# A change to a kernel

A Trainium2 kernel in Tile for eight cores. Each change is traced through the code before it is run; then its result is given, and at the end why.

## The inputs

From the reference program:

~~~python
kernel_name = 'mk_conv_preact_d1_conv_nhwc256_de0d3d'
~~~

The reference program's inputs, by name, type and shape, before any split over the cores:

~~~text
x: bfloat16 [4, 64, 64, 256]
L0_conv_coarse: bfloat16 [4, 32, 32, 256]
L0_conv_attend_w: bfloat16 [256, 256]
L0_conv_select_w: bfloat16 [256, 256]
L0_conv_offset_w: bfloat16 [512, 512]
L0_conv_om_w: bfloat16 [3, 3, 512, 216]
L0_conv_om_b: bfloat16 [216]
L0_conv_dcn_w: bfloat16 [3, 3, 256, 256]
L0_conv_dcn_b: bfloat16 [256]
~~~

## The kernel

This version passes the check below. Parts that the changes do not touch are left out, as marked.

~~~python
from contextlib import ExitStack
import ml_dtypes
import numpy as np
import concourse.bass as bass
import concourse.tile as tile
from concourse import mybir
from concourse.libnrt import (
    PhysicalAddress,
    get_dma_mask_from_physical,
    logical_to_physical_core_id,
)
BF = mybir.dt.bfloat16
F32 = mybir.dt.float32
U16 = mybir.dt.uint16
ALU = mybir.AluOpType
ACTF = mybir.ActivationFunctionType
PSUM = bass.MemoryType.PSUM
SP = mybir.EngineType.SP
POOL = mybir.EngineType.Pool
H = W = 64
C = 256
NG, NK = 8, 9
GK = NG * NK
HALF_ROWS = 32
TROWS, TCOLS = 50, 42
REACH = 8
WROWS = 24
WIN = WROWS * TCOLS
IDX_MAX = 22 * TCOLS + 40
MAGIC = 12582912.0
NBLK = 8
OMS = 216 // 8
UPC = 6 * 64 + 6 * 32
def input_shard_spec():
    b = ("core_a", "core_b")
    return {
        "x": (b, None, None, None),
        "L0_conv_coarse": (b, None, None, None),
        "L0_conv_om_w": (None, None, None, ("core_a", "core_b", "hbm")),
    }
def _consts():
    bf = ml_dtypes.bfloat16
    p = np.arange(128)
    eye = np.eye(128, dtype=np.float32)
    perm = (p[:, None] == ((p % 8) * 16 + p // 8)[None, :]).astype(np.float32)
    mats = np.concatenate([eye, -TCOLS * perm, -perm], axis=1).astype(bf)
    hx = np.zeros((32, 64), np.float32)
    for u in range(64):
        i = u // 2
        o = i - 1 if u % 2 == 0 else i + 1
        hx[i, u] += 0.75
        hx[min(max(o, 0), 31), u] += 0.25
    def up_matrix(shift, lo, hi, first):
        m = np.zeros((4, 32, 6, 64), np.float32)
        n = np.zeros((4, 32, 6, 32), np.float32)
        for j in range(6):
# ... lines 57 to 59 left out
            i = u // 2
            o = i - 1 if u % 2 == 0 else i + 1
            if lo == 0:
                o = min(max(o, 0), 31)
            for row, wt in ((i, 0.75), (o, 0.25)):
                m[row - first, :, j, :] += wt * hx
                n[row - first, :, j, :] += wt * np.eye(32, dtype=np.float32)
        return np.concatenate([m.reshape(128, 384), n.reshape(128, 192)], axis=1)
    mid = up_matrix(1 + 2 * 8, -100, 200, 8)
    ups = np.zeros((2, 2, 128, UPC), np.float32)
    ups[0, 0] = up_matrix(-3, 0, 64, 0)
    ups[1, 0] = mid
# ... lines 72 to 75 left out
    tab = np.zeros((2, 128, 20), np.float32)
    for h in range(2):
        for q in range(8):
            tab[h, :, q] = 32 * h + 4 * q + p // 32 + 1
        for s in range(2):
            tab[h, :, 8 + s] = 32 * s + p % 32 + 1
        tab[h, :, 10] = h
        tab[h, :, 11] = 1 - h
        ky = np.minimum(p // 8, 8) // 3 - 1
        for blk in range(8):
            rb, s = blk // 2, blk % 2
            start = 32 * h + 8 * rb + ky - REACH
            colbase = -1 if s == 0 else 23
            tab[h, :, 12 + blk] = IDX_MAX - ((63 - start) * TCOLS + 63 - colbase)
    grp = (p[:, None] // 8 == p[None, :] // 8).astype(np.float32) / (8.0 * H * W)
    kc = np.zeros((1, 216), np.float32)
    for ch in range(144):
        k = (ch // 2) % 9
        kc[0, ch] = (k // 3 - 1) if ch % 2 == 0 else (k % 3 - 1)
    hup = np.zeros((4, 32, 3, 2, 4, 32), np.float32)
    for kx in range(3):
# ... lines 97 to 103 left out
    for r in range(8):
        pair[r, :, r // 2 * 2 : r // 2 * 2 + 2] = 1.0
    return mats, ups, tab, grp, kc.astype(bf), pair, hup.reshape(128, 768).astype(bf)
def kernel(tc, ins, outs):
    nc = tc.nc
    V, A, P, T, S = nc.vector, nc.scalar, nc.gpsimd, nc.tensor, nc.sync
    x, coarse = ins["x"], ins["L0_conv_coarse"]
    out = outs[0]
    mats_np, ups_np, tab_np, grp_np, kc_np, pair_np, hup_np = _consts()
    mats_d = nc.inline_tensor(mats_np, name="c_mats")
    ups_d = nc.inline_tensor(ups_np, name="c_ups")
    tab_d = nc.inline_tensor(tab_np, name="c_tab")
    grp_d = nc.inline_tensor(grp_np, name="c_grp")
    pair_d = nc.inline_tensor(pair_np, name="c_pair")
    hup_d = nc.inline_tensor(hup_np, name="c_hup")
    kc_d = nc.inline_tensor(kc_np, name="c_kc")
    group = [list(range(8))]
    recv = nc.dram_tensor("recv", [4, H, W, C], BF, kind="Internal")
    iscr = [nc.dram_tensor(f"iscr{b}", [GK, 16, 32], U16, kind="Internal") for b in range(NBLK)]
    spid = S.partition_id()
    h = S.snap(spid % 2)
    with ExitStack() as top:
        const = top.enter_context(tc.tile_pool(name="const", bufs=1))
        wk = top.enter_context(tc.tile_pool(name="wk", bufs=1))
        wp3 = top.enter_context(tc.tile_pool(name="wp3", bufs=1))
        psp = top.enter_context(tc.tile_pool(name="psp", bufs=1, space=PSUM))
        mats = const.tile([128, 384], BF, name="mats")
        ident, mrow, mcol = mats[:, 0:128], mats[:, 128:256], mats[:, 256:384]
        tab = const.tile([128, 20], F32, name="tab")
        brow = const.tile([128, 216], BF, name="brow")
        ones = const.tile([128, 128], BF, name="ones")
        dcnb = const.tile([128, 2], BF, name="dcnb")
        sel = const.tile([128, 2, C], BF, name="sel")
        tabs = [
            const.tile([128, TROWS, TCOLS, 2], BF, name="tabL"),
            const.tile([128, TROWS, TCOLS, 2], BF, name="tabR"),
        ]
        Wf = const.tile([128, 2, 8, 2 * 9 * OMS], BF, name="Wf")
        Wd = const.tile([128, 9, 2, C], BF, name="Wd")
        xs = const.tile([128, 3, 2, 2, 34, 32], BF, name="xs")
        cv = const.tile([128, 2, 34, 32], BF, name="cv")
        zs = const.tile([128, 8, 8, 3, OMS], BF, name="zs")
        hup = const.tile([128, 3, 2, 128], BF, name="hup")
        fcx = const.tile([128, 16, C], BF, name="fcx")
        small = const.tile([128, 64], F32, name="small")
        def bank(name="ps"):
            return psp.tile([128, 512], F32, name=name, tag="ps", bufs=3)
        def zquad(q, later=None):
            for half in range(2):
                z = bank("z")
                n = 0
                for c in range(2):
                    for ky in range(3):
                        l = cv[:, c, 4 * q + ky : 4 * q + ky + 4, :].rearrange("p r c -> p (r c)")
                        w0 = (c * 9 + 3 * ky) * OMS
                        T.matmul(
                            z[:, 0 : 12 * OMS],
                            l,
                            Wf[:, 1, 4 * half : 4 * half + 4, w0 : w0 + 3 * OMS],
                            start=n == 0,
                            stop=n == 5,
                        )
                        n += 1
                if later is None:
                    zstore(q, half, z)
                else:
                    zlate.append((q, half, z))
        def zstore(q, half, z):
            A.copy(zs[:, q, 4 * half : 4 * half + 4].rearrange("p r k m -> p (r k m)"), z[:, 0 : 12 * OMS])
        zlate = []
        def conv_tile(b, t, om):
            rb, s = b // 2, b % 2
            o = om[:, t, 0:216]
            T.matmul(o, ones[:], brow[:], start=True, stop=False)
            for kx in range(3):
                T.matmul(o, hup[:, kx, s, :], zs[:, 2 * rb + t, :, kx, :], start=False, stop=False)
            for kt in range(2):
                for k in range(9):
                    r = 8 * rb + 4 * t + k // 3
                    l = xs[:, k % 3, kt, s, r : r + 4, :].rearrange("p r c -> p (r c)")
                    w0 = (kt * 9 + k) * OMS
                    T.matmul(o, l, Wf[:, 0, :, w0 : w0 + OMS], start=False, stop=kt == 1 and k == 8)
        def new_om():
            return psp.tile([128, 2, 256], F32, name="om", tag="om", bufs=2)
        class Prep:
            def __init__(self, b, om):
                self.b, self.om = b, om
            def coords(self):
                b, om = self.b, self.om
                rb, s = b // 2, b % 2
                u = wk.tile([128, 2, GK, 2], F32, name="u")
                uv = u[:].rearrange("p t (k g) y -> p t k g y", g=NG)
                for t in range(2):
                    q = om[:, t, 0:144].rearrange("p (g k y) -> p k g y", k=NK, y=2)
                    A.activation(uv[:, t, :, :, 0], q[:, :, :, 0], ACTF.Relu, bias=tab[:, 2 * rb + t : 2 * rb + t + 1])
                    A.activation(uv[:, t, :, :, 1], q[:, :, :, 1], ACTF.Relu, bias=tab[:, 8 + s : 9 + s])
                self.v = wk.tile([128, 2, GK, 2], F32, name="v")
                A.activation(self.v[:], u[:], ACTF.Relu, bias=small[:, 32:33], scale=-1.0)
                self.m = wk.tile([128, 2, GK], BF, name="m")
                A.activation(
                    self.m[:].rearrange("p t (k g) -> p t k g", g=NG),
                    om[:, :, 144:216].rearrange("p t (g k) -> p t k g", k=NK),
                    ACTF.Sigmoid,
                )
            def round(self):
                r = wk.tile([128, 2, GK, 2], F32, name="r")
                V.tensor_scalar(r[:], self.v[:], -0.5, MAGIC, ALU.add, ALU.add)
                self.nn = wk.tile([128, 2, 2, GK], BF, name="nn")
                A.activation(
                    self.nn[:].rearrange("p t y e -> p t e y"), r[:], ACTF.Identity, bias=small[:, 33:34]
                )
            def index(self):
                b, nn = self.b, self.nn
                ip = bank("ip")
                for t in range(2):
                    o = ip[0:GK, 0:256].rearrange("p (l h) -> p l h", h=16)[:, :, 8 * t : 8 * t + 8]
                    T.matmul(o, nn[:, t, 0], mrow, start=True, stop=False)
                    T.matmul(o, nn[:, t, 1], mcol, start=False, stop=True)
                sidx = wk.tile([GK, 16, 16], F32, name="sidx")
                A.activation(
                    sidx[:],
                    ip[0:GK, 0:256].rearrange("p (l h) -> p l h", h=16),
                    ACTF.Relu,
                    bias=tab[0:GK, 12 + b : 13 + b],
                    scale=-1.0,
                )
                self.ixt = wk.tile([GK, 16, 2, 16], U16, name="ixt")
                for y in range(2):
                    A.activation(
                        self.ixt[:, :, y], sidx[:], ACTF.Relu, bias=small[0:GK, 35 + y : 36 + y], scale=-1.0
                    )
            def index_store(self):
                S.dma_start(out=iscr[self.b][:], in_=self.ixt[:].rearrange("e l y i -> e l (y i)"))
            def index_direct(self, lo, hi):
                if lo == 0:
                    self.ix = wk.tile([128, NK, 32], U16, name="ix", bufs=2)
                for k in range(lo, hi):
                    S.dma_start(
                        out=self.ix[:, k, :], in_=self.ixt[NG * k : NG * k + NG].rearrange("g l y i -> g l (y i)")
                    )
            def index_load(self):
                b = self.b
                self.ix = wk.tile([128, NK, 32], U16, name="ix", bufs=2)
                S.dma_start(out=self.ix[:], in_=iscr[b][:].rearrange("(k g) l i -> (g l) k i", g=NG))
            def frac(self):
                self.fr = wk.tile([128, 2, 2, GK], BF, name="fr")
                nv = self.nn[:].rearrange("p t y e -> p t e y")
                V.tensor_tensor(self.fr[:].rearrange("p t y e -> p t e y"), self.v[:], nv, ALU.subtract)
            def wy0(self):
                self.wy = wk.tile([128, 2, 2, GK], BF, name="wy")
                V.tensor_tensor(self.wy[:, :, 0], self.m[:], self.fr[:, :, 0], ALU.mult)
            def wy1(self):
                V.tensor_tensor(self.wy[:, :, 1], self.m[:], self.wy[:, :, 0], ALU.subtract)
            def w40(self):
                self.w4 = wk.tile([128, 2, 2, 2, GK], BF, name="w4")
                fx = self.fr[:, :, 1].unsqueeze(2).broadcast_to([128, 2, 2, GK])
                V.tensor_tensor(self.w4[:, :, 0], self.wy[:], fx, ALU.mult)
            def w41(self):
                V.tensor_tensor(self.w4[:, :, 1], self.wy[:], self.w4[:, :, 0], ALU.subtract)
            def weights(self):
                self.frac()
                self.wy0()
                self.wy1()
                self.w40()
                self.w41()
            def weights_t(self, both=False):
                self.wT = wk.tile([GK, 2, 512, 2], BF, name="wT", bufs=2)
                for y in range(2):
                    wp = bank("wp")
                    for xx in range(2):
                        for t in range(2):
                            o = wp[0:GK].rearrange("p (n x) -> p n x", x=2)[:, 128 * t : 128 * t + 128, xx]
                            T.matmul(o, self.w4[:, t, xx, y], ident, start=True, stop=True)
                    (V.tensor_copy if both and y else A.copy)(
                        self.wT[:, y], wp[0:GK].unsqueeze(2).broadcast_to([GK, 512, 2])
                    )
        def load_x(b):
            for t in range(2):
                r = 8 * (b // 2) + 4 * t
                S.dma_start(
                    out=fcx[:, 2 * b + t, :],
                    in_=x[0, bass.ds(h * 32 + r, 4), 32 * (b % 2) : 32 * (b % 2) + 32, :],
                )
        preps = {}
        w3s = {}
        def load_w(j):
            b, k3 = j // 3, j % 3
            if b >= NBLK:
                return
            w3 = w3s[j] = wp3.tile([128, 3, 2048], BF, name="w3", bufs=3)
            wT = preps[b].wT
            for kk in range(3):
                k = 3 * k3 + kk
                S.dma_start(
                    out=w3[:, kk],
                    in_=wT[NG * k : NG * k + NG]
                    .rearrange("g y n d -> g (y n d)")
                    .unsqueeze(1)
                    .broadcast_to([NG, 16, 2048]),
                )
        with ExitStack() as st:
            sp = st.enter_context(tc.tile_pool(name="start", bufs=1))
            attw = sp.tile([128, 2, C], BF, name="attw")
            offx = sp.tile([128, 2, 512], BF, name="offx")
            offc = sp.tile([128, 2, 512], BF, name="offc")
            omw = sp.tile([128, 9, 4 * OMS], BF, name="omw")
            wmine = sp.tile([128, 2, 2 * 9 * OMS], BF, name="wmine")
            selT = sp.tile([128, 2, C], BF, name="selT")
            AT = sp.tile([128, 4, 512], BF, name="AT")
            grp = sp.tile([128, 128], F32, name="grp")
            dg = sp.tile([128, 2, 128], F32, name="dg")
            mfb = sp.tile([128, 2], BF, name="mfb")
            part = sp.tile([128, 4], F32, name="part")
            parts = sp.tile([128, 8, 4], F32, name="parts")
            picked = sp.tile([128, 4, 8], F32, name="picked")
            pair = sp.tile([128, 8], F32, name="pair")
            xo = sp.tile([128, 16, 258], BF, name="xo")
            xh = sp.tile([128, C], BF, name="xh")
            xT = sp.tile([128, 2, 34, W], BF, name="xT")
            sp.tile([128, 4600], BF, name="pad")
            cg = sp.tile([128, 9, C], BF, name="cg")
            ups = sp.tile([128, 3, UPC], BF, name="ups")
            manual = tc.manual_schedule(
                engines={mybir.EngineType.PE, mybir.EngineType.DVE, SP, mybir.EngineType.Activation, POOL}
            )
            st.enter_context(manual)
            V.memset(ones[:], 1.0)
            V.memset(brow[:], 0.0)
            V.memset(small[:, 32:33], 65.0)
            V.memset(small[:, 33:34], -MAGIC)
            V.memset(small[:, 22:24], -0.5)
            V.memset(small[:, 35:36], float(IDX_MAX))
            V.memset(small[:, 36:37], float(IDX_MAX + TCOLS))
            V.memset(xo[:, :, 0:1], 1.0)
            V.memset(xo[:, :, 257:258], 1.0)
            P.memset(xs[:, 0, :, 0, :, 0:1], 0.0)
            P.memset(xs[:, 2, :, 1, :, 31:32], 0.0)
            P.memset(tabs[0][:, :, 0, :], 0.0)
            P.memset(tabs[1][:, :, 41, :], 0.0)
            apid = A.partition_id()
            ha = A.snap(apid % 2)
            offw = ins["L0_conv_offset_w"]
            base = [(11, 0), (14, 0), (16, 1), (16, 4), (16, 7), (16, 10), (15, 13), (12, 16), (9, 19)]
            def load_coarse(g):
                mul, off = base[g]
                S.dma_start(
                    out=cg[:, g, :],
                    in_=coarse[0, bass.ds(h * mul + off, 4), :, :].rearrange("r w c -> (r w) c"),
                )
            S.dma_start(out=sel[:], in_=ins["L0_conv_select_w"].rearrange("(t p) f -> p t f", p=128))
# ... lines 354 to 356 left out
            S.dma_start(out=offc[:], in_=offw[256:512, :].rearrange("(p t) f -> p t f", t=2))
            A.dma_start(out=ups[:], in_=ups_d[bass.ds(ha, 1), :, :].rearrange("o p (v n) -> (o p) v n", v=3))
            A.activation(small[:, 34:35], small[:, 32:33], ACTF.Sigmoid)
            load_coarse(1)
            load_coarse(2)
# ... lines 362 to 366 left out
            A.dma_start(out=attw[:], in_=ins["L0_conv_attend_w"].rearrange("(t p) f -> p t f", p=128))
            A.dma_start(out=tab[:], in_=tab_d[bass.ds(ha, 1), :, :].rearrange("o p c -> (o p) c"))
            A.dma_start(out=hup[:], in_=hup_d[:, :].rearrange("p (k s c) -> p k s c", k=3, s=2))
            A.dma_start(out=pair[:], in_=pair_d[bass.ds(apid, 1), :, :].rearrange("o p c -> (o p) c"))
# ... lines 371 to 385 left out
            with tc.collective(replica_groups=group, shared_outs=[Wf[:], parts[:]], sems=3) as wcc:
# ... lines 387 to 415 left out
                def table(g):
                    v = {1: 1, 6: 2}.get(g, 0)
                    nr = 6 if g < 8 else 2
                    r0 = 6 * g
                    msk = tab[:, 10:11] if g == 0 else tab[:, 11:12] if g >= 7 else None
                    for c in range(2):
                        ps = bank()
                        T.matmul(ps[:, 0 : nr * 64], cg[:, g, c:C:2], ups[:, v, 0 : nr * 64], start=True, stop=True)
                        psv = ps[:, 0 : nr * 64].rearrange("p (r w) -> p r w", w=W)
                        o = tabs[0][:, r0 : r0 + nr, 1:42, c]
                        i = psv[:, :, 0:41]
                        if msk is None:
                            A.copy(o, i)
                        else:
                            A.activation(o, i, ACTF.Copy, scale=msk)
                        o = tabs[1][:, r0 : r0 + nr, 0:41, c]
                        i = psv[:, :, 23:64]
                        if msk is None:
                            V.tensor_copy(o, i)
                        else:
                            V.tensor_scalar(o, i, msk, None, ALU.mult)
                def vertical(g):
                    v = {1: 1, 6: 2}.get(g, 0)
                    r0 = 6 * g - 8
                    lo = max(-r0, 0)
                    ps = bank()
                    for c in range(2):
                        T.matmul(ps[:, 192 * c : 192 * c + 192], cg[:, g, c:C:2], ups[:, v, 384:UPC], start=True, stop=True)
                    (A.copy if g % 2 else V.tensor_copy)(
                        cv[:, :, r0 + lo : r0 + 6, :],
                        ps[:, 0:384].rearrange("p (t r w) -> p t r w", t=2, w=32)[:, :, lo:6, :],
                    )
                vertical(1)
                vertical(2)
                gram = [psp.tile([128, 512], F32, name=f"gram{c}", tag="dp", bufs=2) for c in range(2)]
                def stats(t, i, first, last):
                    T.matmul(gram[0][:, 0:129], t[:, i, 1:129], t[:, i, 0:129], start=first, stop=last)
                    T.matmul(gram[1][:, 0:129], t[:, i, 129:257], t[:, i, 129:258], start=first, stop=last)
# ... lines 454 to 485 left out
            for half in (1, 0):
                wcc.wait_inc(wcc.sems[half], 16, acquire=[Wf[:, half]])
            wcc.wait_inc(wcc.sems[2], 16, acquire=[parts[:]])
            table(0)
            om0, om1 = new_om(), new_om()
# ... lines 491 to 499 left out
            pst = psp.tile([128, 2, C], F32, name="pst", tag="f", bufs=1).rearrange("p t c -> p (t c)")
# ... lines 501 to 518 left out
            def normalized(s, lo, hi, engs):
                for c in range(2):
                    for kx in (1, 0, 2):
                        a = 32 * s + kx - 1
                        a0, a1 = max(a, 0), min(a + 32, 64)
                        o = xs[:, kx, c, s, lo:hi, a0 - a : a1 - a]
                        i = xT[:, c, lo:hi, a0:a1]
                        if engs[c] is A:
                            A.activation(o, i, ACTF.Identity, bias=nb[:, c : c + 1], scale=sc[:, c : c + 1])
                        else:
                            engs[c].tensor_scalar(o, i, sc[:, c : c + 1], nb[:, c : c + 1], ALU.mult, ALU.add)
                if lo == 0 or hi == 34:
                    row, msk = (0, 10) if lo == 0 else (33, 11)
                    hv = xs[:, :, :, s, row, :].rearrange("p a b w -> p (a b) w")
                    engs[1 if engs[1] is P else 0].tensor_scalar(hv, hv, tab[:, msk : msk + 1], None, ALU.mult)
            normalized(0, 0, 10, (V, A))
            for q in zlate:
                zstore(*q)
            table(1)
            conv_tile(0, 0, om0)
            table(2)
            table(3)
            conv_tile(0, 1, om0)
            table(4)
            normalized(1, 0, 10, (V, V))
# ... lines 544 to 548 left out
            normalized(0, 10, 34, (V, P))
            p0.coords()
            p0.round()
            conv_tile(1, 0, om1)
            p0.index()
            p0.index_direct(0, 3)
            p0.weights()
            p0.weights_t(True)
            load_w(0)
            p0.index_direct(3, 9)
            load_w(1)
            load_w(2)
            table(5)
            table(6)
            conv_tile(1, 1, om1)
            normalized(1, 10, 34, (V, P))
            V.tensor_copy(small[:, 24:26], dcnb[:])
            p1.coords()
            table(7)
            table(8)
            for g in (3, 4, 5, 6):
                vertical(g)
            p1.round()
            p1.index()
            p1.index_store()
            p1.index_load()
            zquad(2)
        with ExitStack() as st:
            gp = st.enter_context(tc.tile_pool(name="gp", bufs=1, reuse_waits="tile"))
            def gather(b, k3):
                rb, s = b // 2, b % 2
                words = tabs[s][:].rearrange("p r c e -> p (r c e)").bitcast(F32)
                g3 = gp.tile([128, 3, 2048], BF, name="g3", bufs=3)
                for kk in range(3):
                    k = 3 * k3 + kk
                    r0 = (8 * rb + k // 3) * TCOLS
                    P.indirect_copy(
                        g3[:, kk].bitcast(F32).rearrange("p (n e) -> p n e", e=2),
                        words[:, r0 : r0 + WIN].rearrange("p (n e) -> p n e", e=2),
                        preps[b].ix[:, k, :],
                        True,
                    )
                return g3
            def blend_taps(g3, w3):
                s3 = gp.tile([128, 3, 1024], BF, name="s3", bufs=3)
                for kk in range(3):
                    V.tensor_tensor(g3[:, kk], g3[:, kk], w3[:, kk], ALU.mult)
                    V.tensor_tensor(s3[:, kk], g3[:, kk, 0:1024], g3[:, kk, 1024:2048], ALU.add)
                return s3
            def blend(g3, w3, xsum, between=None, between2=None):
                V.tensor_tensor(g3[:], g3[:], w3[:], ALU.mult)
                if between:
                    between()
                s3 = gp.tile([128, 3, 1024], BF, name="s3", bufs=3)
                if xsum:
                    V.tensor_tensor(g3[:, :, 0:1024], g3[:, :, 0:1024], g3[:, :, 1024:2048], ALU.add)
                    if between2:
                        between2()
                    gv = g3[:, :, 0:1024].rearrange("p k (n x e) -> p k n x e", x=2, e=2)
                    o = s3[:, :, 0:512].rearrange("p k (n e) -> p k n e", e=2)
                    V.tensor_tensor(o, gv[:, :, :, 0], gv[:, :, :, 1], ALU.add)
                else:
                    V.tensor_tensor(s3[:], g3[:, :, 0:1024], g3[:, :, 1024:2048], ALU.add)
                return s3
            def dcn(dp, s3, k3, xsum):
                n = 1 if xsum else 2
                for kk in range(3):
                    for e in range(2):
                        for half in range(2):
                            for xx in range(n):
                                T.matmul(
                                    dp[:, half, :],
                                    Wd[:, 3 * k3 + kk, e, half * 128 : half * 128 + 128],
                                    s3[:, kk, 2 * xx + e : 512 * n : 2 * n],
                                    start=(k3 + kk + e + half + xx == 0),
                                    stop=(k3 == 2 and kk == 2 and e == 1 and half == 1 and xx == n - 1),
                                )
            def base(b):
                rb, s = b // 2, b % 2
                f = psp.tile([128, 2, C], F32, name="f", tag="f", bufs=1)
                for t in range(2):
                    r = 8 * rb + 4 * t + 1
                    for c in range(2):
                        l = xs[:, 1, c, s, r : r + 4, :].rearrange("p r c -> p (r c)")
                        T.matmul(f[:, t], l, sel[:, c, :], start=t + c == 0, stop=False)
                    T.matmul(f[:, t], ident, fcx[:, 2 * b + t, :], start=False, stop=False)
                return f
            def finish(b, f, rr):
                for t in range(2):
                    for half in range(2):
                        T.matmul(
                            f[:, t, half * 128 : half * 128 + 128],
                            rr[:, half, 128 * t : 128 * t + 128],
                            ident,
                            start=False,
                            stop=t + half == 2,
                        )
                A.copy(fcx[:, 2 * b : 2 * b + 2], f[:])
            def rect(bi, h0, b):
                rb, s = b // 2, b % 2
                return recv[
                    bi, 32 * h0 + 8 * rb : 32 * h0 + 8 * rb + 8, 32 * s : 32 * s + 32, :
                ].rearrange("(t r) w c -> r w t c", t=2)
            def rows_of(dram, b):
                rb, s = b // 2, b % 2
                return dram[:].rearrange("b (h r) w c -> (b h) r w c", h=2)[1:8, 8 * rb : 8 * rb + 8, 32 * s : 32 * s + 32, :]
            def send(cc, j, blocks, late=()):
                for arm in tc.SwitchCoreId([POOL], n=128):
                    me = arm.logical % 8
                    root = arm.logical - me
                    if me == 0:
                        if j == 0:
                            cc.wait_entry_barrier(synchronizes=[recv[:]])
                        total = sum(
                            bin(get_dma_mask_from_physical(logical_to_physical_core_id(root + q), arm.pa.phys)).count("1")
                            for q in range(1, 8)
                        )
                        if blocks:
                            cc.wait_inc(cc.sems[j], total * len(blocks), acquire=[rows_of(recv, b) for b in blocks])
                        for b in late:
                            P.dma_start(out=rows_of(out, b), in_=rows_of(recv, b))
                        continue
                    phys = logical_to_physical_core_id(root)
                    pa = PhysicalAddress.from_phys(phys)
                    mask = get_dma_mask_from_physical(arm.pa.phys, phys)
                    for b in blocks:
                        cc.remote_dma(
                            rect(me // 2, me % 2, b),
                            fcx[:, 2 * b : 2 * b + 2, :],
                            remote_sem=cc.sems[j],
                            pid=pa.pnc,
                            routing_id=pa.rid,
                            dma_engine_mask=mask,
                        )
                for b in blocks:
                    for t in range(2):
                        r = 8 * (b // 2) + 4 * t
                        S.dma_start(out=out[0, r : r + 4, 32 * (b % 2) : 32 * (b % 2) + 32, :], in_=fcx[:, 2 * b + t, :])
            sends = {b: ([b - 1], [b - 2] if b > 1 else []) for b in range(1, 7)}
            sends[7] = ([6], [5, 6])
            engines = {mybir.EngineType.PE, mybir.EngineType.DVE, SP, mybir.EngineType.Activation, POOL}
            with tc.collective(replica_groups=group, shared_outs=[recv[:]], sems=8) as cc:
                with tc.manual_schedule(engines=engines):
                    om = new_om()
                    conv_tile(2, 0, om)
                    zquad(3)
                    last = None
                    load_x(0)
                    nsent = 0
                    for b in range(NBLK):
                        dp = psp.tile([128, 2, C], F32, name="dp", tag="dp", bufs=2)
                        nxt = None
                        prv = preps.get(b + 1)
                        xsum = (False, b < NBLK - 2, False)
                        if b + 2 < NBLK:
                            conv_tile(b + 2, 1, om)
                            nxt = preps[b + 2] = Prep(b + 2, om)
                            nxt.coords()
                        g3 = gather(b, 0)
                        if b == 0:
                            s3 = blend_taps(g3, w3s[0])
                            p1.frac()
                            p1.wy0()
                            p1.wy1()
                            p1.w40()
                        else:
                            s3 = blend(g3, w3s[3 * b], xsum[0], prv.w40 if prv else None)
                        if b + 1 < NBLK:
                            load_x(b + 1)
                        if prv:
                            prv.w41()
                        if last:
                            finish(*last)
                        if prv:
                            prv.weights_t()
                        load_w(3 * b + 3)
                        dcn(dp, s3, 0, xsum[0])
                        g3 = gather(b, 1)
                        s3 = blend(g3, w3s[3 * b + 1], xsum[1], None, nxt.round if nxt else None)
                        load_w(3 * b + 4)
                        dcn(dp, s3, 1, xsum[1])
                        if b + 4 < 8:
                            zquad(b + 4)
                        if nxt:
                            nxt.index()
                            nxt.index_store()
                        if b + 3 < NBLK:
                            om = new_om()
                            conv_tile(b + 3, 0, om)
                        f = base(b)
                        g3 = gather(b, 2)
                        if b in sends:
                            send(cc, nsent, *sends[b])
                            nsent += 1
                        if b == NBLK - 1:
                            s3 = blend_taps(g3, w3s[3 * b + 2])
                        else:
                            s3 = blend(g3, w3s[3 * b + 2], xsum[2], nxt.frac if nxt else None)
                        load_w(3 * b + 5)
                        if nxt:
                            nxt.index_load()
                            nxt.wy0()
                            nxt.wy1()
                        dcn(dp, s3, 2, xsum[2])
                        rr = wk.tile([128, 2, C], BF, name="rr", bufs=2)
                        for half in range(2):
                            A.activation(rr[:, half], dp[:, half], ACTF.Relu, bias=small[:, 24 + half : 25 + half])
                        last = (b, f, rr)
                    finish(*last)
                    send(cc, nsent, [7], [7])
~~~

## The check

Each version is built for the chip and then run in the instruction-level simulator with its race detector on. The run must end, and the outputs must be finite and agree with the reference within bounds. A version can fail by a data race, a semaphore race, a deadlock, NaN or inf, wrong values, a read of memory that it has not written, or a refusal by the build. The simulator fills memory that was never written with NaN and refuses most reads of bytes that still belong to an earlier tile. Tile gives a tile its slot at its first write; tiles of one tag take their slots in the order in which the code first writes them, while other ready work may be reordered; a deadlock over slots is found when the kernel is built.

## Change 1, to the kernel above

~~~diff
--- before.py
+++ after.py
@@ -27,6 +27,8 @@
 WROWS = 24
 WIN = WROWS * TCOLS
 IDX_MAX = 22 * TCOLS + 40
+FCOLS = 66
+FMAX = 64 * FCOLS + 64
 MAGIC = 12582912.0
 NBLK = 8
 OMS = 216 // 8
@@ -119,6 +121,7 @@
     kc_d = nc.inline_tensor(kc_np, name="c_kc")
     group = [list(range(8))]
     recv = nc.dram_tensor("recv", [4, H, W, C], BF, kind="Internal")
+    recv_far = nc.dram_tensor("recv_far", [4, H, W, C], BF, kind="Internal")
     iscr = [nc.dram_tensor(f"iscr{b}", [GK, 16, 32], U16, kind="Internal") for b in range(NBLK)]
     spid = S.partition_id()
     h = S.snap(spid % 2)
@@ -146,6 +149,11 @@
         hup = const.tile([128, 3, 2, 128], BF, name="hup")
         fcx = const.tile([128, 16, C], BF, name="fcx")
         small = const.tile([128, 64], F32, name="small")
+        reach = const.tile([128, 2 * NBLK], F32, name="reach")
+        reachs = const.tile([128, 8, 1], F32, name="reachs")
+        reach1 = const.tile([128, 1], F32, name="reach1")
+        far = const.tile([128, 1], BF, name="far")
+        farn = const.tile([128, 1], mybir.dt.int32, name="farn")
         def bank(name="ps"):
             return psp.tile([128, 512], F32, name=name, tag="ps", bufs=3)
         def zquad(q, later=None):
@@ -186,8 +194,19 @@
         def new_om():
             return psp.tile([128, 2, 256], F32, name="om", tag="om", bufs=2)
         class Prep:
-            def __init__(self, b, om):
-                self.b, self.om = b, om
+            def __init__(self, b, om, whole=None):
+                self.b, self.om, self.whole = b, om, whole
+            def farthest(self):
+                for i in range(2):
+                    past = wk.tile([128, 2, 144], BF, name="past")
+                    A.activation(
+                        past[:],
+                        self.om[:, :, 0:144],
+                        ACTF.Relu,
+                        bias=small[:, 40:41],
+                        scale=1.0 - 2 * i,
+                        accum_out=reach[:, 2 * self.b + i : 2 * self.b + i + 1],
+                    )
             def coords(self):
                 b, om = self.b, self.om
                 rb, s = b // 2, b % 2
@@ -213,24 +232,27 @@
                     self.nn[:].rearrange("p t y e -> p t e y"), r[:], ACTF.Identity, bias=small[:, 33:34]
                 )
             def index(self):
-                b, nn = self.b, self.nn
+                b, nn, row = self.b, self.nn, mrow
+                origin, top = tab[0:GK, 12 + b : 13 + b], 35
+                if self.whole is not None:
+                    row, origin, top = self.whole, small[0:GK, 39:40], 37
                 ip = bank("ip")
                 for t in range(2):
                     o = ip[0:GK, 0:256].rearrange("p (l h) -> p l h", h=16)[:, :, 8 * t : 8 * t + 8]
-                    T.matmul(o, nn[:, t, 0], mrow, start=True, stop=False)
+                    T.matmul(o, nn[:, t, 0], row, start=True, stop=False)
                     T.matmul(o, nn[:, t, 1], mcol, start=False, stop=True)
                 sidx = wk.tile([GK, 16, 16], F32, name="sidx")
                 A.activation(
                     sidx[:],
                     ip[0:GK, 0:256].rearrange("p (l h) -> p l h", h=16),
                     ACTF.Relu,
-                    bias=tab[0:GK, 12 + b : 13 + b],
+                    bias=origin,
                     scale=-1.0,
                 )
                 self.ixt = wk.tile([GK, 16, 2, 16], U16, name="ixt")
                 for y in range(2):
                     A.activation(
-                        self.ixt[:, :, y], sidx[:], ACTF.Relu, bias=small[0:GK, 35 + y : 36 + y], scale=-1.0
+                        self.ixt[:, :, y], sidx[:], ACTF.Relu, bias=small[0:GK, top + y : top + y + 1], scale=-1.0
                     )
             def index_store(self):
                 S.dma_start(out=iscr[self.b][:], in_=self.ixt[:].rearrange("e l y i -> e l (y i)"))
@@ -331,6 +353,7 @@
             V.memset(brow[:], 0.0)
             V.memset(small[:, 32:33], 65.0)
             V.memset(small[:, 33:34], -MAGIC)
+            V.memset(small[:, 40:41], 1.0 - REACH)
             V.memset(small[:, 22:24], -0.5)
             V.memset(small[:, 35:36], float(IDX_MAX))
             V.memset(small[:, 36:37], float(IDX_MAX + TCOLS))
@@ -575,22 +598,26 @@
             zquad(2)
         with ExitStack() as st:
             gp = st.enter_context(tc.tile_pool(name="gp", bufs=1, reuse_waits="tile"))
-            def gather(b, k3):
+            depth = 3
+            def gather(b, k3, whole=None):
                 rb, s = b // 2, b % 2
-                words = tabs[s][:].rearrange("p r c e -> p (r c e)").bitcast(F32)
-                g3 = gp.tile([128, 3, 2048], BF, name="g3", bufs=3)
+                g3 = gp.tile([128, 3, 2048], BF, name="g3", bufs=depth)
                 for kk in range(3):
                     k = 3 * k3 + kk
-                    r0 = (8 * rb + k // 3) * TCOLS
+                    if whole is None:
+                        r0 = (8 * rb + k // 3) * TCOLS
+                        words = tabs[s][:].rearrange("p r c e -> p (r c e)").bitcast(F32)[:, r0 : r0 + WIN]
+                    else:
+                        words = whole[:].rearrange("p r c e -> p (r c e)").bitcast(F32)
                     P.indirect_copy(
                         g3[:, kk].bitcast(F32).rearrange("p (n e) -> p n e", e=2),
-                        words[:, r0 : r0 + WIN].rearrange("p (n e) -> p n e", e=2),
+                        words.rearrange("p (n e) -> p n e", e=2),
                         preps[b].ix[:, k, :],
                         True,
                     )
                 return g3
             def blend_taps(g3, w3):
-                s3 = gp.tile([128, 3, 1024], BF, name="s3", bufs=3)
+                s3 = gp.tile([128, 3, 1024], BF, name="s3", bufs=depth)
                 for kk in range(3):
                     V.tensor_tensor(g3[:, kk], g3[:, kk], w3[:, kk], ALU.mult)
                     V.tensor_tensor(s3[:, kk], g3[:, kk, 0:1024], g3[:, kk, 1024:2048], ALU.add)
@@ -599,7 +626,7 @@
                 V.tensor_tensor(g3[:], g3[:], w3[:], ALU.mult)
                 if between:
                     between()
-                s3 = gp.tile([128, 3, 1024], BF, name="s3", bufs=3)
+                s3 = gp.tile([128, 3, 1024], BF, name="s3", bufs=depth)
                 if xsum:
                     V.tensor_tensor(g3[:, :, 0:1024], g3[:, :, 0:1024], g3[:, :, 1024:2048], ALU.add)
                     if between2:
@@ -623,6 +650,11 @@
                                     start=(k3 + kk + e + half + xx == 0),
                                     stop=(k3 == 2 and kk == 2 and e == 1 and half == 1 and xx == n - 1),
                                 )
+            def relu(dp):
+                rr = wk.tile([128, 2, C], BF, name="rr", bufs=2)
+                for half in range(2):
+                    A.activation(rr[:, half], dp[:, half], ACTF.Relu, bias=small[:, 24 + half : 25 + half])
+                return rr
             def base(b):
                 rb, s = b // 2, b % 2
                 f = psp.tile([128, 2, C], F32, name="f", tag="f", bufs=1)
@@ -644,15 +676,15 @@
                             stop=t + half == 2,
                         )
                 A.copy(fcx[:, 2 * b : 2 * b + 2], f[:])
-            def rect(bi, h0, b):
+            def rect(dram, bi, h0, b):
                 rb, s = b // 2, b % 2
-                return recv[
+                return dram[
                     bi, 32 * h0 + 8 * rb : 32 * h0 + 8 * rb + 8, 32 * s : 32 * s + 32, :
                 ].rearrange("(t r) w c -> r w t c", t=2)
             def rows_of(dram, b):
                 rb, s = b // 2, b % 2
                 return dram[:].rearrange("b (h r) w c -> (b h) r w c", h=2)[1:8, 8 * rb : 8 * rb + 8, 32 * s : 32 * s + 32, :]
-            def send(cc, j, blocks, late=()):
+            def send(cc, j, blocks, late=(), recv=recv):
                 for arm in tc.SwitchCoreId([POOL], n=128):
                     me = arm.logical % 8
                     root = arm.logical - me
@@ -673,7 +705,7 @@
                     mask = get_dma_mask_from_physical(arm.pa.phys, phys)
                     for b in blocks:
                         cc.remote_dma(
-                            rect(me // 2, me % 2, b),
+                            rect(recv, me // 2, me % 2, b),
                             fcx[:, 2 * b : 2 * b + 2, :],
                             remote_sem=cc.sems[j],
                             pid=pa.pnc,
@@ -687,7 +719,7 @@
             sends = {b: ([b - 1], [b - 2] if b > 1 else []) for b in range(1, 7)}
             sends[7] = ([6], [5, 6])
             engines = {mybir.EngineType.PE, mybir.EngineType.DVE, SP, mybir.EngineType.Activation, POOL}
-            with tc.collective(replica_groups=group, shared_outs=[recv[:]], sems=8) as cc:
+            with tc.collective(replica_groups=group, shared_outs=[recv[:], reachs[:]], sems=9) as cc:
                 with tc.manual_schedule(engines=engines):
                     om = new_om()
                     conv_tile(2, 0, om)
@@ -707,6 +739,8 @@
                         g3 = gather(b, 0)
                         if b == 0:
                             s3 = blend_taps(g3, w3s[0])
+                            p0.farthest()
+                            p1.farthest()
                             p1.frac()
                             p1.wy0()
                             p1.wy1()
@@ -723,6 +757,8 @@
                             prv.weights_t()
                         load_w(3 * b + 3)
                         dcn(dp, s3, 0, xsum[0])
+                        if nxt:
+                            nxt.farthest()
                         g3 = gather(b, 1)
                         s3 = blend(g3, w3s[3 * b + 1], xsum[1], None, nxt.round if nxt else None)
                         load_w(3 * b + 4)
@@ -740,6 +776,11 @@
                         if b in sends:
                             send(cc, nsent, *sends[b])
                             nsent += 1
+                        if b == 6:
+                            V.tensor_reduce(reach1[:], reach[:], axis=mybir.AxisListType.X, op=ALU.max)
+                            cc.remote_dma_broadcast_einops(
+                                reachs[:], reach1[:], remote_sem=cc.sems[8], repeat="R p f -> S p R f"
+                            )
                         if b == NBLK - 1:
                             s3 = blend_taps(g3, w3s[3 * b + 2])
                         else:
@@ -750,9 +791,61 @@
                             nxt.wy0()
                             nxt.wy1()
                         dcn(dp, s3, 2, xsum[2])
-                        rr = wk.tile([128, 2, C], BF, name="rr", bufs=2)
-                        for half in range(2):
-                            A.activation(rr[:, half], dp[:, half], ACTF.Relu, bias=small[:, 24 + half : 25 + half])
-                        last = (b, f, rr)
+                        last = (b, f, relu(dp))
                     finish(*last)
                     send(cc, nsent, [7], [7])
+                    cc.wait_inc(cc.sems[8], 16, acquire=[reachs[:]])
+                    V.tensor_reduce(reach1[:], reachs[:].rearrange("p r o -> p (r o)"), axis=mybir.AxisListType.X, op=ALU.max)
+                    V.tensor_scalar(far[:], reach1[:], 0.0, None, ALU.is_gt)
+                    ps = bank()
+                    T.matmul(ps[:, 0:1], ones[:], far[:], start=True, stop=True)
+                    A.copy(farn[:], ps[:, 0:1])
+        with ExitStack() as st:
+            gp = st.enter_context(tc.tile_pool(name="far", bufs=1))
+            depth = 1
+            anyfar = nc.values_load(farn[0:1, 0:1], min_val=0, max_val=128)
+            with tc.If(anyfar > 0):
+                rowf = gp.tile([128, 128], BF, name="rowf")
+                tabw = gp.tile([128, FCOLS, FCOLS, 2], BF, name="tabw")
+                cgw = gp.tile([128, 12, C], BF, name="cgw")
+                upw = gp.tile([128, 3, 384], BF, name="upw")
+                V.tensor_scalar(rowf[:], mrow, FCOLS / TCOLS, None, ALU.mult)
+                V.memset(small[:, 39:40], 0.0)
+                V.memset(small[:, 37:38], float(FMAX))
+                V.memset(small[:, 38:39], float(FMAX + FCOLS))
+                V.memset(tabw[:, :, 0:66:65, :], 0.0)
+                for v, hh in ((0, 0), (1, 0), (2, 1)):
+                    S.dma_start(out=upw[:, v], in_=ups_d[hh, :, v * UPC : v * UPC + 384])
+                firsts = [0] + list(range(1, 29, 3)) + [28]
+                for g, f0 in enumerate(firsts):
+                    S.dma_start(out=cgw[:, g], in_=coarse[0, f0 : f0 + 4, :, :].rearrange("r w c -> (r w) c"))
+                    v = {0: 1, 11: 2}.get(g, 0)
+                    j0, j1, r0 = {0: (2, 6, 0), 11: (4, 6, 64)}.get(g, (0, 6, 2 * f0 + 2))
+                    for c in range(2):
+                        ps = bank()
+                        T.matmul(ps[:, 0:384], cgw[:, g, c:C:2], upw[:, v], start=True, stop=True)
+                        V.tensor_copy(
+                            tabw[:, r0 : r0 + j1 - j0, 1:65, c],
+                            ps[:, 64 * j0 : 64 * j1].rearrange("p (r w) -> p r w", w=W),
+                        )
+                for b in range(NBLK):
+                    om = new_om()
+                    conv_tile(b, 0, om)
+                    conv_tile(b, 1, om)
+                    p = preps[b] = Prep(b, om, rowf[:])
+                    p.coords()
+                    p.round()
+                    p.index()
+                    p.index_store()
+                    p.index_load()
+                    p.weights()
+                    p.weights_t()
+                    load_x(b)
+                    f = base(b)
+                    dp = psp.tile([128, 2, C], F32, name="dp", tag="dp", bufs=2)
+                    for k3 in range(3):
+                        load_w(3 * b + k3)
+                        dcn(dp, blend(gather(b, k3, tabw), w3s[3 * b + k3], False), k3, False)
+                    finish(b, f, relu(dp))
+                with tc.collective(replica_groups=group, shared_outs=[recv_far[:]], sems=1) as cc:
+                    send(cc, 0, list(range(NBLK)), list(range(NBLK)), recv_far)
~~~

### Trace

1. The diff in order.
 - Constants `FCOLS = 66` and `FMAX = 64 * 66 + 64 = 4288`.
 - DRAM tensor `recv_far`.
 - Const tiles `reach` [128,16], `reachs` [128,8,1], `reach1`, `far`, `farn`.
 - `Prep` gains `whole` and `farthest()`. The latter has two ACT activations reading `self.om` (PSUM, tag "om"), writing `past` (wk) and accumulating into `reach` columns 2b and 2b+1.
 - `index()` selects the row matrix, origin and top column.
 - A memset of `small[:, 40:41]`.
 - `gather`, `blend` and `blend_taps` use `depth`; `gather` takes `whole`.
 - `relu(dp)` is factored out; `rect` and `send` take a DRAM tensor.
 - The collective has 9 semaphores and shares `reachs`.
 - `p0.farthest()` and `p1.farthest()` are called at b = 0 after `blend_taps`; `nxt.farthest()` after the first `dcn`.
 - At b = 6 there is a max reduce and a broadcast on `sems[8]`; at the end a wait, a reduce, a compare, a matmul and a copy to `farn`.
 - A final `tc.If` recomputes every block with a whole-image table and sends through `recv_far`.

2. `reach` coverage. Blocks 0 and 1 are written at b = 0. `nxt = preps[b + 2]` exists for b = 0..5, so blocks 2..7 are written by the end of trip 5. The reduce at b = 6 reads columns 0..15, and all 16 have a writer. The bias column 40 is set to 1 - 8 = -7 in the start section, before any `farthest`. Nothing unwritten is read here.

3. SBUF. The const additions come to about 100 bytes per partition before padding, and `past` is 2·144·2 = 576 bytes. In the last section, `tabw` is 66·66·2·2 = 17424, `cgw` 6144, `upw` 2304, `rowf` 256, `g3` 12288 and `s3` 6144: 44560 bytes. The earlier `gp` held 3·12288 + 3·6144 = 55296. That section is smaller than the one it follows. The PSUM tags are unchanged: ps 3, om 2, dp 2, f 1, which makes 8 banks.

4. The far branch, briefly. `rowf` is -42·66/42 = -66, exact after rounding to bf16. `small` columns 37, 38 and 39 are written before `index()` reads them. For `tabw` rows, g = 0 gives rows 0..3, g = 1 (f0 = 1) gives 4..9, g = 10 (f0 = 28) gives 58..63, and g = 11 (`(4, 6, 64)`) gives 64..65; all 66 rows are covered. Columns 1..64 come from the copies, and 0 and 65 from the memset. `firsts` has 1 + 10 + 1 = 12 entries, matching `cgw`. The contents of `up_matrix` variants are partly left out and cannot be judged here.

5. Broadcast. `reachs` is a shared output of the collective, and the wait acquires it with 16. The `parts` wait in the start section uses the same count, but its sending lines are left out, so the print does not decide this count. `reach1` is rewritten by VectorE after the wait; the earlier DMA read is an access of the same tile that Tile tracks.

6. Lifetime of the om banks. Question: does the new reader in `farthest()` hold a bank that an earlier write needs? `new_om()` uses `tag="om", bufs=2`. In the start section `om0, om1 = new_om(), new_om()` are written by `conv_tile(0, ...)` and `conv_tile(1, ...)`, so both slots are taken. The lines making `p0` and `p1` are left out, but `p0.coords()` follows `conv_tile(0, 1, om0)`, `p1.coords()` follows `conv_tile(1, 1, om1)`, and the constructor stores its `om`; om0 and om1 are the only such tiles.
 Before the change, the last readers of those tiles were the activations in `p0.coords()` and `p1.coords()`, both in the start section. Now `self.om[:, :, 0:144]` is also read by `p0.farthest()` and `p1.farthest()` at b = 0.

7. The third tile of the tag. The second section opens with `om = new_om()` and `conv_tile(2, 0, om)`, the first write of om(2). It needs a slot. A slot is free only when every accessor of om0 (or of om1) has finished, and those accessors now include a `farthest()` that the code puts later. So PE at `conv_tile(2, 0, om)` waits for ACT to run `p0.farthest()` or `p1.farthest()`.

8. What stands before that on ACT. The region is `tc.manual_schedule(engines=engines)` with PE, DVE, SP, Activation and Pool all listed. Trip b = 0 is, in code order: `conv_tile(2, 1, om)` on PE, `nxt.coords()` on ACT, `gather(0, 0)`, `blend_taps`, then `p0.farthest()` on ACT. `nxt.coords()` reads `om[:, t, 0:144]` of om(2), so it waits for `conv_tile(2, 0)` and `conv_tile(2, 1)`. In the written order the chain closes:
 - PE `conv_tile(2, 0)` waits for the slot, thus for ACT `farthest`.
 - ACT `farthest` stands behind ACT `coords` of block 2. The Trainium skill on PSUM states that the ScalarE queue is strict FIFO.
 - ACT `coords` of block 2 waits for PE `conv_tile(2, 1)`, which follows `conv_tile(2, 0)`.
 Neither slot helps, since both old tiles have their last reader behind the same `coords`.

9. Could a reorder open it? `p0.farthest()` depends only on om0, `small` column 40 and the `past` slot, all available early. A scheduler free to lift it above `coords` would avoid the cycle. The manual schedule over all five engines exists to fix the order as written, so the lift is not to be expected; this is the remaining doubt.

10. Later trips, for comparison. At trip b, `nxt.farthest()` reads om(b+2) and comes before `om = new_om()` for block b+3 in the same trip. The first write of om(b+3) finds a slot released by om(b+1), whose `farthest` ran a trip earlier. In steady state no cycle arises; in trip 5 there is no new om. In the far branch each block's `coords` are written before the next block's first write, and `farthest` is not called. Only the two late calls at b = 0 offend.

11. Weighing. The coverage, space and table rows hold. The broadcast count and the hidden table data stay unjudged and would matter only in a run. The slot cycle among om0, om1 and om(2) comes first and holds for the written engine order on every core. The forecast is that the build will find a deadlock over the "om" slots, with PE stuck at `conv_tile(2, 0, om)`.

Verdict before the run: it deadlocks (chance of passing: 9 in 100).

### Result

The version deadlocked.

~~~text
concourse.bass_interp.DeadlockException: Deadlock detected!
Tile om_756 (needed by I-757, InstMatmult from kernel.py::185) is waiting for a slot of tag 'om' (without tag= or offset=, a tile's tag is its name) of pool 'psp' (bufs=2); all of that tag's slots are held by om_387, om_388.
Tile g3_1127 (needed by I-1128, InstIndirectCopy from kernel.py::612) is waiting for a slot of tag 'g3' (without tag= or offset=, a tile's tag is its name) of pool 'gp' (bufs=3); all of that tag's slots are held by g3_1065, g3_903, g3_988.
If the tiles on a line above must be live at the same time, raise bufs= for their tag or give some of them another tag.
Core 0, ins I-758, InstMatmult from kernel.py::187 deadlocked waiting for instruction I-757, InstMatmult from kernel.py::185 to start in instruction I-758
Core 0, ins I-759, InstMatmult from kernel.py::187 deadlocked waiting for instruction I-758, InstMatmult from kernel.py::187 to start in instruction I-759
Core 0, ins I-760, InstMatmult from kernel.py::187 deadlocked waiting for instruction I-759, InstMatmult from kernel.py::187 to start in instruction I-760
Core 0, ins I-761, InstMatmult from kernel.py::193 deadlocked waiting for instruction I-760, InstMatmult from kernel.py::187 to start in instruction I-761
Core 0, ins I-762, InstMatmult from kernel.py::193 deadlocked waiting for instruction I-761, InstMatmult from kernel.py::193 to start in instruction I-762
Core 0, ins I-763, InstMatmult from kernel.py::193 deadlocked waiting for instruction I-762, InstMatmult from kernel.py::193 to start in instruction I-763
Core 0, ins I-767, InstMatmult from kernel.py::193 deadlocked waiting for instruction I-766, InstMatmult from kernels/tile_own_3
~~~

## Trying a fix

Steps 6 to 8 found it: `om_756` is om(2), its `I-757` the first matmul of `conv_tile(2, 0, om)`; `om_387` and `om_388` are om0 and om1. The `g3_1127` line concerns trip 1, past the stall. Both `farthest()` calls must precede om(2)'s `coords()` on ACT.

~~~diff
--- before.py
+++ after.py
@@ -723,4 +723,6 @@
                 with tc.manual_schedule(engines=engines):
                     om = new_om()
+                    p0.farthest()
+                    p1.farthest()
                     conv_tile(2, 0, om)
                     zquad(3)
@@ -740,6 +742,4 @@
                         if b == 0:
                             s3 = blend_taps(g3, w3s[0])
-                            p0.farthest()
-                            p1.farthest()
                             p1.frac()
                             p1.wy0()
~~~

ACT now reads om0 and om1 for the last time before om(2) is first written, and nothing those reads need comes from om(2), so both slots are released and the cycle is gone. Columns 0 to 3 of `reach` keep their writers, and tile sizes are unchanged. The risk lies behind the deadlock: the broadcast of `reachs`, its count of 16, and the collective inside `tc.If` have not yet run. A pass is somewhat likelier than not. Chance of passing: 62 in 100.

The patched version passed the check.

The run confirms that the slot cycle is gone and that nothing behind it fails the check; the patched version was not run on a chip. The patch cures the fault and keeps the whole change. It does not show whether the far branch was taken. The requirement stated before the patch, that both calls must precede om(2)'s `coords()`, is wrong in two ways. One released slot lets om(2) start, so one early call is enough. A place just ahead of that `coords()` would not be enough, because the ACT copies of `zquad(3)` stand before it and wait for matmuls that PE runs after `conv_tile(2, 0, om)`; the patch puts the calls ahead of those copies too. `p0.farthest()` directly after `p0.coords()` in the start section is another place, untested.

## Why change 1 failed

The rule comes from the message: a third tile of a tag with `bufs=2` waits until one of the two holders has had its last use. Before the change, the last readers of om0 and om1 were `p0.coords()` and `p1.coords()`, written ahead of `conv_tile(2, 0, om)`, so a slot came free without any work on om(2).

On a chip. The build stops while the instructions are being ordered, so no program exists and nothing reaches a chip.

The trace in hindsight. The forecast was right, and steps 6 to 8 decided it by the cause the message names. Step 3 holds when recounted: 17424 + 6144 + 2304 + 256 + 12288 + 6144 = 44560 against 55296, and the PSUM tags use 3 + 2 + 2 + 1 = 8 banks. Step 9's doubt is settled: nothing lifted `farthest` above `coords`. Step 8 missed the ACT copies of `zquad(3)`, which close the same cycle ahead of `coords`, so the lift that step 9 names would have had to pass those copies as well. Step 6 rested on left-out lines for the makers of p0 and p1; the holders named in the message agree with it. Step 5's count of 16, left open, matches a repeat broadcast, eight senders adding 2 each. The patched version keeps the broadcast and the far branch unchanged, and it passed.

To carry over. When a change adds a later read of a tile from a rotating tag, check whether that read now waits, through its data or the fixed order of its engine, for work that depends on the first write of the tile that needs a slot. There is a deadlock when this holds for every tile that holds a slot of the tag.
